# A change to a kernel

A Trainium2 kernel in raw Bass. Each change is traced through the code before it is run; then its result is given, and at the end why.

## The inputs

From the reference program:

~~~python
kernel_name = 'mk_early_fusion_d1_tok_img768_r4_7822e2'
~~~

The reference program's inputs, by name, type and shape:

~~~text
x: float32 [32, 3, 224, 224]
txt: float32 [32, 128, 192]
L0_tok_W_lin: float32 [192, 768]
L0_tok_b_lin: float32 [192]
L0_tok_cls_token: float32 [1, 192]
L0_attn_qkv_w: float32 [3, 192, 192]
L0_attn_c_proj_w: float32 [192, 192]
L0_ffn_shared_gate: float32 [192, 384]
L0_ffn_shared_up: float32 [192, 384]
L0_ffn_shared_down: float32 [384, 192]
L0_ffn_routed_gate: float32 [3, 192, 384]
L0_ffn_routed_up: float32 [3, 192, 384]
L0_ffn_routed_down: float32 [3, 384, 192]
L0_ffn_router_w: float32 [192, 3]
L0_ffn_routing_bias: float32 [3]
~~~

## The kernel

This version passes the check below. Parts that the changes do not touch are left out, as marked.

~~~python
from contextlib import ExitStack
import concourse.bass as bass
from concourse import mybir
F32 = mybir.dt.float32
F32R = mybir.dt.float32r
I32 = mybir.dt.int32
ALU = mybir.AluOpType
ACT = mybir.ActivationFunctionType
AX_X = mybir.AxisListType.X
BATCH, CHANNELS, IMAGE = 32, 3, 224
GRID = 14
PATCH = IMAGE // GRID
PATCH_DIM = CHANNELS * PATCH * PATCH
PATCHES = GRID * GRID
TXT, DIM = 128, 192
HEADS, HEAD_DIM = 12, 16
EXPERTS, INNER = 3, 384
FFNS = EXPERTS + 1
TOKENS = 1 + PATCHES + TXT
LN_EPS, RMS_EPS, ATTN_SCALE = 1e-5, 1.1920928955078125e-07, 0.12
RSQRT_MAGIC = 0x5F3759DF
RSQRT_STEPS = 8
CUBIC_GAIN = 8 / 3
ROOT_GAIN = 2 * CUBIC_GAIN
P = 128
H = 64
KT = PATCH_DIM // P
FIRST = 2
ROW_TILES = -(-(BATCH - FIRST) * PATCHES // P)
OPENING_TILES = 6
DOUBLE_TURNS = 12
TILES = 3
SEEN = 1 + PATCHES
# ... lines 34 to 37 left out
COLS = 2 * P + COLS2
COLS1 = COLS - P
TILE_AT = [0, P, 2 * P]
TILE_COLS = [P, P, COLS2]
QK = 2 * DIM
REST = DIM - P
WIDE = DIM + REST
BLOCKS = DIM // H
PAIRS = HEADS // 2
GROUP = 4
GROUPS = HEADS // GROUP
SLOT = 32
SQUARE = 2 * HEAD_DIM + 2
HALF_V = DIM // 2
QV = DIM + HALF_V
P_LAST = COLS
P_MID = COLS + COLS2
P_COLS = P_MID + COLS1
W_QKV, W_PROJ = 0, 3 * DIM
W_ROWS = 4 * DIM
R_COLS = EXPERTS + EXPERTS % 2
CHUNKS = INNER // P
UNITS = FFNS * CHUNKS
SUMS = 2
ROUTED = UNITS - CHUNKS
HIGH_AT = GROUP * (2 * COLS - P + COLS2)
EARLY_HIGH = 7
SPLIT_AT = [0, 4, 8, 10, 11, 12]
QKV_BANK = [6, 0, 2]
N2_BANK = [3, 0, 1]
VALUE_BANK = [2, 3, 0]
KEEP_BANK = [6, 7, 2, 3, 6, 7]
XT_BANK, YT_BANK, EMBED_BANK, ROUTER_BANK, ROUTE_BANK, PROJ_BANK, DOWN_BANK = 6, 6, 2, 0, 7, 0, 4
SPLIT_PARTS = len(SPLIT_AT) - 1
START_EMBED_BANK, START_XT_BANK, START_YT_BANK = [EMBED_BANK, 4], [XT_BANK, 4], 4
START_STEP_BANK = [0, 6]
START_QKV_BANK = [QKV_BANK, [0, 4, 2]]
START_SCORE_BANK = [0, 4]
START_KEEP_BANK = [KEEP_BANK, [6, 7, 4, 5, 6, 7]]
class Signal:
    def __init__(self, sem, per_batch):
        self.sem, self.per_batch = sem, per_batch
    def at(self, batch, count):
        return self.per_batch * batch + count
def later(batch):
    return not (isinstance(batch, int) and batch == 0)
def build(nc, kept_rows, kept_weights, xp, x_first, txt, w_tok, bias, w_a, w_b, w_ffn, w_route, w_down, b_router, rot_cos, rot_sin,
          mask, identity, out):
    with ExitStack() as ctx:
        def sb(name, shape, dt=F32):
            return ctx.enter_context(nc.sbuf_tensor(name, shape, dt))
        def under(name, shape, *others):
            with nc.sbuf_tensor(name, shape, F32) as first:
                pass
            return first, *(sb(other, like, dt) for other, like, dt in others)
        def signal(name, per_batch):
            return Signal(ctx.enter_context(nc.semaphore(name)), per_batch)
        def f32(view):
            return view.bitcast(F32)
# ... lines 97 to 126 left out
        residual = sb("residual", [P, TILES, DIM])
        qt = sb("qt", [P, PAIRS, COLS], F32R)
        kt = sb("kt", [P, PAIRS, COLS], F32R)
        probs, qk_split, _, h_high, _ = under(
            "probs", [P, HEADS, P_COLS], ("qk_split", [P, TILES * 2 * PAIRS, HEAD_DIM, 2, 2], F32R),
            ("before_high", [P, HIGH_AT - TILES * 2 * QK], F32), ("h_high", [P, UNITS, COLS], F32R),
            ("behind_high", [P, HEADS * P_COLS - HIGH_AT - UNITS * COLS], F32))
        y_cols = sb("y_cols", [P, GROUPS, COLS])
        y_wide = sb("y_wide", [P, TILES, WIDE])
        row_sum = sb("row_sum", [P, TILES, HEADS])
        h1 = sb("h1", [P, TILES, DIM])
        stats2 = sb("stats2", [P, TILES, 6])
        mean_var2 = sb("mean_var2", [P, TILES, 2])
        rstd2 = sb("rstd2", [P, 4, TILES])
        xt2 = sb("xt2", [P, BLOCKS, 2, COLS], F32R)
        route_e = sb("route_e", [P, TILES * P])
        route = sb("route", [P, 8, TILES, EXPERTS])
        tanh_g = sb("tanh_g", [P, 2, COLS])
        gated = sb("gated", [P, 2, COLS])
        ht, h_low = under("ht", [P, UNITS, COLS], ("h_low", [P, UNITS, COLS], F32R))
        weight_cols = sb("weight_cols", [P, EXPERTS, COLS])
        out_cols = sb("out_cols", [P, 2, COLS])
        o = sb("o", [P, TILES, DIM])
        squares = sb("squares", [P, 2 * TILES * PAIRS, SQUARE])
        warm = sb("warm", [P, TILES])
        first_bias = squares[:].rearrange("p a b -> p (a b)")[:, 0:QK].rearrange("p (t d) -> p t d", t=2)
        wide = rows[:].rearrange("p t b a d -> p t (b a d)")[:, :, 0:WIDE]
        ps = ctx.enter_context(nc.psum_tensor("ps", [P, 8, 512], F32))
        GATE, UP = (2, 4, 6), (3, 5, 7)
        s_const = ctx.enter_context(nc.semaphore("constants_loaded"))
        s_bias = ctx.enter_context(nc.semaphore("bias_rows_loaded"))
        s_txt0 = ctx.enter_context(nc.semaphore("first_text_loaded"))
        s_x0 = ctx.enter_context(nc.semaphore("first_image_loaded"))
        s_x1 = ctx.enter_context(nc.semaphore("second_image_loaded"))
        s_step = [ctx.enter_context(nc.semaphore(f"patch_step_{j}_loaded")) for j in range(2)]
        s_first_embedded = ctx.enter_context(nc.semaphore("first_images_embedded"))
        s_rows_high = ctx.enter_context(nc.semaphore("rows_high"))
        s_main = ctx.enter_context(nc.semaphore("n1_main_applied"))
        s_ffn_high = ctx.enter_context(nc.semaphore("ffn_high"))
        s_v1 = ctx.enter_context(nc.semaphore("second_v_evicted"))
        s_tok = ctx.enter_context(nc.semaphore("embed_weights_loaded"))
        s_rows = ctx.enter_context(nc.semaphore("raw_rows_loaded"))
        s_ffn = [ctx.enter_context(nc.semaphore(f"raw_ffn_{j}_loaded")) for j in range(SPLIT_PARTS)]
        s_down = ctx.enter_context(nc.semaphore("raw_down_loaded"))
        s_rows_split = ctx.enter_context(nc.semaphore("rows_split"))
        s_ffn_split = ctx.enter_context(nc.semaphore("ffn_split"))
        s_clear = ctx.enter_context(nc.semaphore("buffers_cleared"))
        s_power = ctx.enter_context(nc.semaphore("power_kept"))
        s_halve = ctx.enter_context(nc.semaphore("identity_rounded"))
        s_down_high = ctx.enter_context(nc.semaphore("down_high"))
        s_down_low = ctx.enter_context(nc.semaphore("down_low"))
        x_loaded = signal("x_loaded", 16)
        txt_loaded = signal("txt_loaded", 32)
        hidden_loaded = signal("hidden_loaded", 32)
        rows_stored = signal("rows_stored", 16)
        res_copied = signal("res_copied", 16)
        stored = signal("stored", 32)
        o_copied = signal("o_copied", 16)
        weights_stored = signal("weights_stored", 16)
        weights_loaded = signal("weights_loaded", 16)
        qk_doubled = [signal(f"qk_doubled_{m}", 48) for m in range(PAIRS)]
        embedded = signal("embedded", 1)
        n1_turned = signal("n1_turned", 2)
        qkv_done = signal("qkv_done", TILES)
        qk_turned = signal("qk_turned", 2 * GROUPS)
        score_done = signal("score_done", 2 * PAIRS)
        value_done = signal("value_done", GROUPS)
        y_turned = signal("y_turned", 1)
        yt_turned = signal("yt_turned", 2)
        proj_done = signal("proj_done", 2)
        n2_turned = signal("n2_turned", BLOCKS)
        unit_done = signal("unit_done", UNITS)
        down_done = signal("down_done", 2)
        out_turned = signal("out_turned", 1)
# ... lines 201 to 208 left out
        qt_kept = signal("qt_kept", GROUPS)
        exp_done = signal("exp_done", 2 * PAIRS)
        y_kept = signal("y_kept", GROUPS)
        yt_hi = signal("yt_hi", 2)
# ... lines 213 to 217 left out
        h_weighted = signal("h_weighted", ROUTED)
        shared_low = signal("shared_low", CHUNKS)
        routed_low = signal("routed_low", ROUTED)
        tanh_done = signal("tanh_done", UNITS)
# ... lines 222 to 232 left out
        kt_kept = signal("kt_kept", GROUPS)
        masked = signal("masked", 2 * PAIRS)
        y_ready = signal("y_ready", 1)
        yt_lo = signal("yt_lo", 2)
# ... lines 237 to 242 left out
        gate_used = signal("gate_used", UNITS)
        h_ready = signal("h_ready", UNITS)
        summed = signal("summed", SUMS)
        stats_chain = signal("stats_chain", 1)
        rms_chain = signal("rms_chain", TILES + RSQRT_STEPS)
        row_chain = signal("row_chain", 2)
        stats2_chain = signal("stats2_chain", 1)
        pick_chain = signal("pick_chain", 7)
        out_chain = signal("out_chain", 2)
        def shaped(view, dims, offset=0):
            return bass.AP(view.tensor, view.offset + offset, [list(view.ap[0]), *dims])
        def split_part(t, high):
            q_at, k_at = (0, 2) if high else (2, 0)
            return shaped(qk_split[:], [[2 * DIM + k_at - q_at, 2], [4, DIM // 2], [1, 2]], 2 * t * 2 * DIM + q_at)
        def rotated_part(t):
            return shaped(rotated[:], [[DIM, 2], [2, DIM // 2], [1, 2]], t * QK)
        def squares_of(t):
            return shaped(squares[:], [[PAIRS * SQUARE, 2], [SQUARE, PAIRS], [1, 2 * HEAD_DIM]], t * HEADS * SQUARE)
        def qkv_part(t, at, width, bank=QKV_BANK):
            return ps[:, bank[t]:bank[t] + 2, at:at + width]
        raw = probs[:].rearrange("p a b -> p (a b)")
        raw_a, raw_b = raw[:, 0:W_ROWS], raw[:, W_ROWS:2 * W_ROWS]
        raw_r = raw[:, 2 * W_ROWS:2 * W_ROWS + BLOCKS * R_COLS].rearrange("p (b c) -> p b c", c=R_COLS)
        in_ht = shaped(ht[:], [[BLOCKS * P, SPLIT_AT[3]], [P, BLOCKS], [1, P]])
        raw_f = [in_ht[:, SPLIT_AT[j]:SPLIT_AT[j + 1]] for j in range(3)]
        raw_f += [shaped(spare[:], [[BLOCKS * P, 1], [P, BLOCKS], [1, P]]) for spare in (tanh_g, gated)]
        x1_at = 2 * W_ROWS + BLOCKS * R_COLS
        start_x = [raw[:, at:at + KT * SEEN].rearrange("p (j c) -> p j c", c=SEEN) for at in (x1_at, x1_at + KT * SEEN)]
        step_at = x1_at + 2 * KT * SEEN
        step_x = (raw[:, step_at:step_at + 2 * KT * P].rearrange("p (t j c) -> p t j c", t=2, c=P), x_s[:])
        start_h = (residual, h0)
        raw_rest = shaped(weight_cols[:], [[REST, UNITS], [1, REST]])
        block = ctx.enter_context(nc.Block())
        tile_rows = kept_rows.rearrange("(s p) d -> s p d", p=P)
        weight_rows = kept_weights.rearrange("e (t p) -> p (e t)", p=P)
        weight_spread = bass.AP(kept_weights.tensor, kept_weights.offset, [[0, P], [TILES * P, EXPERTS], [1, COLS]])
        batch_rows = kept_rows[0:(BATCH - FIRST) * PATCHES].rearrange("(b n) d -> b n d", n=PATCHES)
        def turns(engine, turn):
            at, double, single = OPENING_TILES, 2, 2 + DOUBLE_TURNS
            turn(1, at, 1, True, True, True, True, True)
            with engine.Fori(0, DOUBLE_TURNS) as j:
                turn(j + double, 2 * j + at + 1, 2, True, True, True, True, True)
            at += 1 + 2 * DOUBLE_TURNS
            left = ROW_TILES - at
            with engine.Fori(0, left) as j:
                turn(j + single, j + at, 1, True, True, True, True, True)
            for i in range(single + left, BATCH + 1):
                turn(i, ROW_TILES, 0, i < BATCH, i + 2 < BATCH, i + 1 < BATCH, i < BATCH, True)
        @block.sync
        def _(sp):
# ... lines 293 to 318 left out
            def store_rows(at, n, held=embed_rows):
                sp.wait_ge(rows_added.sem, rows_added.at(at, n))
                for t in range(n):
                    sp.dma_start(tile_rows[at + t], held[:, t, :]).then_inc(rows_stored.sem, 16)
            def load_hidden(b, stored):
                sp.wait_ge(n1_applied.sem, n1_applied.at(b - 1, 1))
                sp.wait_ge(res_copied.sem, res_copied.at(b - 2, 16))
                sp.wait_ge(rows_stored.sem, rows_stored.at(stored - 1, 16))
                sp.dma_start(h0[1:P, 0, :], batch_rows[b - FIRST, 0:P - 1, :]).then_inc(hidden_loaded.sem, 16)
                sp.dma_start(h0[0:SEEN1, 1, :], batch_rows[b - FIRST, P - 1:PATCHES, :]).then_inc(hidden_loaded.sem, 16)
                sp.dma_start(h0[SEEN1:P, 1, :], txt[b, 0:TXT1, :]).then_inc(txt_loaded.sem, 16)
                sp.dma_start(h0[0:REAL2, 2, :], txt[b, TXT1:TXT, :]).then_inc(txt_loaded.sem, 16)
            def double_q(m):
                kept = m % 2
                sp.dma_start(f32(qt[1 - kept:P:2, m, :]), f32(qt[kept:P:2, m, :])).then_inc(qk_doubled[m].sem, 16)
            def double_k(m):
                kept, done = m % 2, qk_doubled[m].sem
                sp.dma_start(f32(kt[1 - kept:P:4, m, :]), f32(kt[kept + 2:P:4, m, :])).then_inc(done, 16)
                sp.dma_start(f32(kt[3 - kept:P:4, m, :]), f32(kt[kept:P:4, m, :])).then_inc(done, 16)
            def double_group(g, b, q):
                sp.wait_ge(kt_kept.sem, kt_kept.at(b, g + 1))
                if q:
                    sp.wait_ge(qt_kept.sem, qt_kept.at(b, g + 1))
                for m in (2 * g, 2 * g + 1):
                    if q:
                        double_q(m)
                    double_k(m)
            def store_out(b):
                sp.wait_ge(summed.sem, summed.at(b, SUMS))
                sp.dma_start(out[b, 0:2 * P, :].rearrange("(t p) d -> p t d", p=P), o[:, 0:2, :]).then_inc(stored.sem, 16)
                sp.dma_start(out[b, 2 * P:TOKENS, :], o[0:REAL2, 2, :]).then_inc(stored.sem, 16)
                sp.wait_ge(stored.sem, stored.at(b, 32))
            def spread_weights(b):
                sp.wait_ge(pick_chain.sem, pick_chain.at(b, 7))
                sp.dma_start(weight_rows, route[:, 6].rearrange("p t e -> p (t e)"), allow_slow_non_contiguous=True).then_inc(weights_stored.sem, 16)
                if later(b):
                    sp.wait_ge(h_weighted.sem, h_weighted.at(b - 1, ROUTED))
                sp.wait_ge(weights_stored.sem, weights_stored.at(b, 16))
                sp.dma_start(weight_cols[:], weight_spread).then_inc(weights_loaded.sem, 16)
            def turn(i, at, N, D, T, L, A, F):
                b0, b1, b2, b3 = i + 2, i + 1, i, i - 1
                sp.wait_ge(h1_ready.sem, h1_ready.at(b3, 1))
                if later(b3):
                    store_out(b3 - 1)
                sp.dma_start(o[:], h1[:]).then_inc(o_copied.sem, 16)
                spread_weights(b3)
                if L:
                    if A:
                        sp.wait_ge(h1_ready.sem, h1_ready.at(b2, 1))
                    sp.wait_ge(hidden_loaded.sem, hidden_loaded.at(b1 - FIRST, 32))
                    sp.wait_ge(txt_loaded.sem, txt_loaded.at(b1 - 1, 32))
                    sp.dma_start(residual[:], h0[:]).then_inc(res_copied.sem, 16)
                if T:
                    load_hidden(b0, at)
                if L:
                    for g in range(GROUPS):
                        double_group(g, b1, g > 0)
                if N:
                    store_rows(at, N)
            def double_all(b):
                for g in range(GROUPS):
                    double_group(g, b, True)
            store_rows(0, 2)
            double_all(0)
# ... lines 383 to 396 left out
        def _(pe):
            def mm(dst, lhs, rhs, first, last):
                return nc.tensor.matmul(dst, lhs, rhs, start=first, stop=last)
            def turned(dst, src, n):
                return nc.tensor.transpose(dst, src, ident[0:n, 0:n])
            def tile_cols(t):
                return slice(TILE_AT[t], TILE_AT[t] + TILE_COLS[t])
            def split_by_rows(dst, act_t, cols, w0, w1):
                w = slice(w0, w1)
                dst = dst[0:cols.stop - cols.start]
                mm(dst, act_t[:, 0, cols], wa_hi[:, w], True, False)
                mm(dst, act_t[:, 0, cols], wa_lo[:, w], False, False)
                mm(dst, act_t[:, 1, cols], wa_hi[:, w], False, False)
                mm(dst, act_t[:, 2, cols], wb[:, w], False, False)
                return mm(dst, act_t[:, 3, cols], wb[:, w], False, True)
            def turn_wide(half, wide, bank, done):
                for t in range(TILES):
                    n = TILE_COLS[t]
                    last = turned(ps[:, bank + half, tile_cols(t)], wide[0:n, t, half * P:half * P + P], n)
                last.then_inc(done.sem, 1)
            def embed_first(x, bank):
                for t, n in enumerate((P, SEEN1)):
                    for j in range(KT):
                        last = mm(ps[0:n, bank, t * DIM:(t + 1) * DIM], x[:, j, t * P:t * P + n],
                                  w_tok_s[:, j, :], j == 0, j == KT - 1)
                last.then_inc(s_first_embedded, 1)
            def embed_tile(t, x, bank):
                for j in range(KT):
                    last = mm(ps[:, bank, t * DIM:(t + 1) * DIM], x[:, t, j, :], w_tok_s[:, j, :], j == 0, j == KT - 1)
                last.then_inc(embedded.sem, 1)
            def embed(at, n):
                pe.wait_ge(x_loaded.sem, x_loaded.at(at - 4 + n, 0))
                for t in range(n):
                    embed_tile(t, x_s, EMBED_BANK)
            def unit(k, b, at, D, A):
                if k == 0:
                    pe.wait_ge(xt2_hi.sem, xt2_hi.at(b, BLOCKS))
                    pe.wait_ge(xt2_lo.sem, xt2_lo.at(b, BLOCKS))
                    if D:
                        pe.wait_ge(rows_added.sem, rows_added.at(at, 0))
                    if A:
                        pe.wait_ge(qt_kept.sem, qt_kept.at(b + 1, 2))
                        pe.wait_ge(kt_kept.sem, kt_kept.at(b + 1, 2))
                elif k == 1:
                    if later(b):
                        pe.wait_ge(summed.sem, summed.at(b - 1, SUMS))
                elif k == 2:
                    if A:
                        pe.wait_ge(qt_kept.sem, qt_kept.at(b + 1, GROUPS))
                    pe.wait_ge(route_seen.sem, route_seen.at(b, 1))
                else:
                    pe.wait_ge(h_ready.sem, h_ready.at(b, k - 2))
                for j in range(BLOCKS):
                    for w, x in ((0, 0), (0, 1), (1, 0)):
                        first, last = j + w + x == 0, j == BLOCKS - 1 and w == 1
                        mm(ps[:, GATE[k % 3], 0:COLS], wf[0:H, k, j, w, :], xt2[0:H, j, x, :], first, last)
                        done = mm(ps[:, UP[k % 3], 0:COLS], wf[H:P, k, j, w, :], xt2[H:P, j, x, :], first, last)
                done.then_inc(unit_done.sem, 1)
            def score(n, b, F):
                p = n // 2
                if n:
                    pe.wait_ge(exp_done.sem, exp_done.at(b, n))
                elif F:
                    pe.wait_ge(route_exp.sem, route_exp.at(b - 1, 1))
                if n % 2 == 0:
                    pe.wait_ge(qk_doubled[p].sem, qk_doubled[p].at(b, 48))
                score_products(n, 0)
            def score_products(n, bank):
                p = n // 2
                for j in range(2):
                    r = slice(H * j, H * j + H)
                    if n % 2 == 0:
                        mm(ps[:, bank + j, 0:COLS], kt[r, p, 0:P], qt[r, p, :], True, True)
                    else:
                        last = mm(ps[:, bank + j, 0:COLS1], kt[r, p, P:2 * P], qt[r, p, P:COLS], True, True)
                if n % 2 == 0:
                    for j in range(2):
                        r = slice(H * j, H * j + H)
                        last = mm(ps[0:COLS2, bank + j, P_LAST:P_MID], kt[r, p, tile_cols(2)], qt[r, p, tile_cols(2)], True, True)
                last.then_inc(score_done.sem, 1)
            def start_score(n):
# ... lines 478 to 484 left out
            def value(g, b, F):
                if g == 0:
                    pe.wait_ge(v_kept.sem, v_kept.at(b, TILES))
                    if F:
                        pe.wait_ge(h_ready.sem, h_ready.at(b - 1, UNITS - 2))
                elif g == 2:
                    pe.wait_ge(exp_done.sem, exp_done.at(b, 2 * PAIRS))
                pe.wait_ge(masked.sem, masked.at(b, 4 * g + 4))
                for t in range(TILES):
# ... lines 494 to 500 left out
            def norm1_turn(b, F, bank=XT_BANK):
                pe.wait_ge(n1_applied.sem, n1_applied.at(b, 1))
                if F:
                    pe.wait_ge(h_ready.sem, h_ready.at(b - 2, UNITS))
                for half in range(2):
                    turn_wide(half, wide, bank, n1_turned)
            def y_to_rows(b):
                pe.wait_ge(y_kept.sem, y_kept.at(b, GROUPS))
                for t in range(TILES):
                    n = TILE_COLS[t]
                    for g in range(GROUPS):
                        last = turned(ps[0:n, t, g * P:(g + 1) * P], y_cols[:, g, tile_cols(t)], P)
                last.then_inc(y_turned.sem, 1)
            def project_qkv(t, b, A, bank=QKV_BANK):
# ... lines 515 to 522 left out
            def y_to_cols(b, F, bank=YT_BANK):
                pe.wait_ge(y_ready.sem, y_ready.at(b, 1))
                if F:
                    pe.wait_ge(h_ready.sem, h_ready.at(b - 1, UNITS))
                for half in range(2):
                    turn_wide(half, y_wide, bank, yt_turned)
# ... lines 529 to 536 left out
            def norm2_turn(b):
                for t in range(TILES):
                    pe.wait_ge(n2_applied.sem, n2_applied.at(b, t + 1))
                    for j in range(BLOCKS):
                        n = TILE_COLS[t]
                        x = rows[0:n, t, j].rearrange("p a d -> p (a d)")
                        last = turned(ps[:, N2_BANK[j], tile_cols(t)], x, n)
                        if t == TILES - 1:
                            last.then_inc(n2_turned.sem, 1)
# ... lines 546 to 555 left out
            def qk_tile(n, t, bank):
                c, at = TILE_COLS[t], (2 * t + n % 2) * PAIRS + n // 2 * 2
                x = qk_split[0:c, at:at + 2].rearrange("p h d s b -> p (h d s b)")
                return nc.tensor.transpose(ps[:, bank, tile_cols(t)].bitcast(F32R), x, ident_r[0:c, 0:c])
            def qk_group(n, bank):
                for t in range(TILES):
                    last = qk_tile(n, t, bank)
                last.then_inc(qk_turned.sem, 1)
            def first_groups(b, bank=KEEP_BANK):
                for t in range(TILES):
                    pe.wait_ge(qk_lo.sem, qk_lo.at(b, t + 1))
                    for n in range(2):
                        last = qk_tile(n, t, bank[n])
                        if t == TILES - 1:
                            last.then_inc(qk_turned.sem, 1)
            def router(b):
                pe.wait_ge(xt2_hi.sem, xt2_hi.at(b, BLOCKS))
                pe.wait_ge(xt2_lo.sem, xt2_lo.at(b, BLOCKS))
                for j in range(BLOCKS):
                    for x in range(2):
                        last = mm(ps[0:R_COLS, ROUTER_BANK, 0:COLS], wr[:, j, :], xt2[:, j, x, :],
                                  j + x == 0, j + x == BLOCKS)
                last.then_inc(router_done.sem, 1)
            def route_turn(b, A):
                pe.wait_ge(route_exp.sem, route_exp.at(b, 1))
                if A:
                    pe.wait_ge(kt_kept.sem, kt_kept.at(b + 1, GROUPS))
                for t in range(TILES):
                    last = mm(ps[:, ROUTE_BANK, t * P:t * P + R_COLS], route_e[0:H, t * P:(t + 1) * P], ident[0:H, 0:R_COLS],
                              True, True)
                last.then_inc(route_turned.sem, 1)
            def wait_low(k, b, A):
                if k < CHUNKS:
                    pe.wait_ge(shared_low.sem, shared_low.at(b, k + 1))
                else:
                    pe.wait_ge(routed_low.sem, routed_low.at(b, k - CHUNKS + 1))
            def down_main(units, b, A):
                for k in units:
                    if k == 0 and not later(b):
                        pe.wait_ge(s_down_low, 2)
                    wait_low(k, b, A)
                    acc = ps[:, DOWN_BANK, 0:COLS]
                    mm(acc, w_down_hi[:, k, :], h_low[:, k, :], k == 0, False)
                    mm(acc, w_down_lo[:, k, :], h_high[:, k, :], False, False)
                    last = mm(acc, w_down_hi[:, k, :], h_high[:, k, :], False, k == UNITS - 1)
                    if k == UNITS - 1:
                        last.then_inc(down_done.sem, 1)
            def down_rest(units, b, A):
                for k in units:
                    wait_low(k, b, A)
                    w = w_down_rest[:, k].rearrange("p s c -> p (s c)")
                    mm(ps[:, DOWN_BANK + 1, 0:COLS], w, h_low[:, k, :], k == 0, False)
                    last = mm(ps[:, DOWN_BANK + 1, 0:COLS], w, h_high[:, k, :], False, k == UNITS - 1)
                    if k == UNITS - 1:
                        last.then_inc(down_done.sem, 1)
            def out_turn(b):
                pe.wait_ge(out_kept.sem, out_kept.at(b, 1))
                for t in range(TILES):
                    for a in range(2):
                        at = (2 * (t % 2) + a) * P
                        last = turned(ps[0:TILE_COLS[t], DOWN_BANK + t // 2, at:at + P], out_cols[:, a, tile_cols(t)], P)
                last.then_inc(out_turned.sem, 1)
            def turn(i, at, N, D, T, L, A, F):
                b0, b1, b2, b3 = i + 2, i + 1, i, i - 1
                for k in range(UNITS):
                    unit(k, b3, at, D, A)
                    if k == 0:
                        route_turn(b3, A)
                    if A:
                        score(k, b2, F)
                if A:
                    for g in range(GROUPS):
                        value(g, b2, F)
                if L:
                    norm1_turn(b1, F)
                if A:
                    y_to_rows(b2)
                down_main(range(0, 1), b3, A)
                if L:
                    for t in range(TILES):
                        project_qkv(t, b1, A)
                    pe.wait_ge(v_kept.sem, v_kept.at(b1, 1))
                if A:
                    y_to_cols(b2, F)
                down_main(range(1, 5), b3, A)
                if A and L:
                    pe.wait_ge(v_kept.sem, v_kept.at(b1, 2))
                if A:
                    project_y(b2)
                if N:
                    pe.wait_ge(v_kept.sem, v_kept.at(b1, 3))
                    embed(at, N)
                down_main(range(5, 9), b3, A)
                down_rest(range(0, 6), b3, A)
                if A:
                    norm2_turn(b2)
                down_main(range(9, UNITS), b3, A)
                down_rest(range(6, UNITS), b3, A)
                if L:
                    first_groups(b1)
                    for n in range(2, 2 * GROUPS):
                        qk_turn(n, b1, at, N)
                out_turn(b3)
                if A:
                    router(b2)
            def start_qk_turn(n, b):
                bank = START_KEEP_BANK[b][n]
                if n == 4:
                    pe.wait_ge(qt_kept.sem, qt_kept.at(b, 1))
                elif n == 5:
                    pe.wait_ge(kt_kept.sem, kt_kept.at(b, 1))
                qk_group(n, bank)
# ... lines 668 to 690 left out
            for t in range(TILES):
# ... lines 692 to 694 left out
                project_qkv(t, 1, False, START_QKV_BANK[1])
            for n in range(2 * PAIRS):
                start_score(n)
                if n == 0:
# ... lines 699 to 724 left out
        def _(act):
            def copy(dst, src):
                return nc.scalar.activation(dst, src, ACT.Copy)
            def by_pair(view):
                return view.rearrange("p a (c d) -> p a c d", d=2 * HEAD_DIM)
            def scaled(dst, src, coef, t):
                return nc.scalar.activation(dst, src, ACT.Identity, bias=coef[:, 3, t:t + 1], scale=coef[:, 0, t:t + 1])
            def tanh(k, b):
                act.wait_ge(unit_done.sem, unit_done.at(b, k + 1))
                if k >= 2:
                    act.wait_ge(gate_used.sem, gate_used.at(b, k - 1))
                nc.scalar.activation(tanh_g[:, k % 2, :], ps[:, GATE[k % 3], 0:COLS], ACT.Tanh,
                                     scale=0.5).then_inc(tanh_done.sem, 1)
            def exp(n, b, bank=0):
# ... lines 739 to 744 left out
                nc.scalar.activation(dst, src, ACT.Exp, scale=ATTN_SCALE / ROOT_GAIN ** 2).then_inc(exp_done.sem, 1)
            def keep_high(h, dst, bank, turned, b, done):
                act.wait_ge(turned.sem, turned.at(b, h + 1))
                copy(dst, ps[:, bank, 0:COLS]).then_inc(done.sem, 1)
            def keep_y(g, b):
                act.wait_ge(value_done.sem, value_done.at(b, g + 1))
                copy(y_cols[:, g, :], ps[:, VALUE_BANK[g], 0:COLS]).then_inc(y_kept.sem, 1)
            def round_h(units, b):
                for k in units:
                    if k < CHUNKS:
                        act.wait_ge(h_ready.sem, h_ready.at(b, k + 1))
                    else:
                        act.wait_ge(h_weighted.sem, h_weighted.at(b, k - CHUNKS + 1))
                    copy(h_high[:, k, :], ht[:, k, :]).then_inc(h_rounded.sem, 1)
            def turn(i, at, N, D, T, L, A, F):
                b0, b1, b2, b3 = i + 2, i + 1, i, i - 1
                for k in range(UNITS):
                    if F:
                        tanh(k, b3)
                    if A:
                        exp(k, b2)
# ... lines 766 to 779 left out
                if A:
                    keep_y(0, b2)
                    keep_y(1, b2)
                    round_h(range(0, CHUNKS), b3)
                    keep_y(2, b2)
                if L:
                    for h in range(2):
                        keep_high(h, xt[:, 2 * h, :], XT_BANK + h, n1_turned, b1, xt_hi)
                round_h(range(CHUNKS if A else 0, EARLY_HIGH), b3)
                if L:
                    for t in range(TILES):
# ... lines 791 to 800 left out
                if A and not L:
                    for h in range(2):
                        keep_high(h, xt[:, 2 * h, :], YT_BANK + h, yt_turned, b2, yt_hi)
                round_h(range(EARLY_HIGH, UNITS), b3)
                if A:
                    act.wait_ge(n2_ready.sem, n2_ready.at(b2, 1))
# ... lines 807 to 809 left out
                if L:
                    for t in range(TILES):
                        act.wait_ge(rot_ready.sem, rot_ready.at(b1, t + 1))
                        copy(split_part(t, True), rotated_part(t)).then_inc(qk_hi.sem, 1)
                if A:
                    for j in range(BLOCKS):
                        keep_high(j, xt2[:, j, 0, :], N2_BANK[j], n2_turned, b2, xt2_hi)
                act.wait_ge(down_done.sem, down_done.at(b3, 2))
                copy(out_cols[:], ps[:, DOWN_BANK:DOWN_BANK + 2, 0:COLS]).then_inc(out_kept.sem, 1)
                if L:
# ... lines 820 to 851 left out
            def start_qk_high(b):
                for t in range(TILES):
                    act.wait_ge(rot_ready.sem, rot_ready.at(b, t + 1))
                    copy(split_part(t, True), rotated_part(t)).then_inc(qk_hi.sem, 1)
            def start_keep_q(g, b):
                act.wait_ge(qk_turned.sem, qk_turned.at(b, 2 * g + 1))
                twice = shaped(ps[:], [[0, 2], [1, COLS]], START_KEEP_BANK[b][2 * g] * 512)
                copy(qt[:, 2 * g:2 * g + 2, :], twice).then_inc(qt_kept.sem, 1)
# ... lines 860 to 880 left out
            for t in range(TILES):
                start_keep_qkv(t, 1)
            for n in range(2 * PAIRS):
                exp(n, 0, START_SCORE_BANK[n % 2])
            for g in range(GROUPS):
# ... lines 886 to 911 left out
        def _(pool):
            def mask_last(p, b):
                pool.wait_ge(exp_done.sem, exp_done.at(b, 2 * p + 1))
                d = probs[0:REAL2, 2 * p:2 * p + 2, P_LAST:P_MID]
                nc.gpsimd.tensor_tensor(d, d, shaped(causal[0:REAL2], [[0, 2], [1, COLS2]]), ALU.mult).then_inc(masked.sem, 1)
            def mask_full(p, b):
                pool.wait_ge(exp_done.sem, exp_done.at(b, 2 * p + 2))
                d = shaped(probs[:], [[P_COLS, 2], [P_MID, 2], [1, P]], 2 * p * P_COLS)
                nc.gpsimd.tensor_tensor(d, d, shaped(causal[:], [[0, 2], [0, 2], [1, P]]), ALU.mult).then_inc(masked.sem, 1)
            def inverse_root(b, moments, mv, coef, root, ready):
                pool.wait_ge(moments.sem, moments.at(b, 1))
                nc.gpsimd.tensor_tensor(coef[:, 1, :], mv[:, :, 1], power[:, 0, :], ALU.add).then_inc(root.sem, 1)
                pool.wait_ge(root.sem, root.at(b, 1))
                nc.gpsimd.tensor_tensor(coef[:, 0, :], coef[:, 1, :], power[:, 1, :], ALU.pow).then_inc(root.sem, 1)
                pool.wait_ge(root.sem, root.at(b, 2))
                nc.gpsimd.tensor_tensor(coef[:, 2, :], mv[:, :, 0], coef[:, 0, :], ALU.mult).then_inc(root.sem, 1)
                pool.wait_ge(root.sem, root.at(b, 3))
                nc.gpsimd.tensor_tensor(coef[:, 3, :], coef[:, 2, :], power[:, 2, :], ALU.mult).then_inc(ready.sem, 1)
            def weigh(units, b):
                for k in units:
                    if k == CHUNKS:
                        pool.wait_ge(weights_loaded.sem, weights_loaded.at(b, 16))
                    pool.wait_ge(h_ready.sem, h_ready.at(b, k + 1))
                    nc.gpsimd.tensor_tensor(ht[:, k, :], ht[:, k, :], weight_cols[:, k // CHUNKS - 1, :],
                                            ALU.mult).then_inc(h_weighted.sem, 1)
            def low_h(k, b):
                pool.wait_ge(h_rounded.sem, h_rounded.at(b, k + 1))
                nc.gpsimd.tensor_tensor(h_low[:, k, :], ht[:, k, :], f32(h_high[:, k, :]), ALU.subtract).then_inc(routed_low.sem, 1)
            def turn(i, at, N, D, T, L, A, F):
                for p in range(PAIRS):
                    if A:
                        mask_last(p, i)
                        mask_full(p, i)
                    if L and p == 2:
                        inverse_root(i + 1, n1_moments, mean_var, rstd, n1_root, n1_ready)
                    if p > 2:
                        weigh(range(2 * p - 3, 2 * p - 1), i - 1)
                weigh(range(2 * PAIRS - 3, UNITS), i - 1)
                if A:
                    for k in range(CHUNKS, UNITS):
                        low_h(k, i - 1)
                    inverse_root(i, n2_moments, mean_var2, rstd2, n2_root, n2_ready)
            for n, value in enumerate((LN_EPS, -0.5, -1.0)):
                nc.gpsimd.memset(power[:, n, :], value).then_inc(s_power, 1)
            pool.wait_ge(s_power, 3)
            for b in range(2):
                inverse_root(b, n1_moments, mean_var, rstd, n1_root, n1_ready)
            for p in range(PAIRS):
                mask_last(p, 0)
                mask_full(p, 0)
            inverse_root(0, n2_moments, mean_var2, rstd2, n2_root, n2_ready)
            turns(pool, turn)
        @block.vector
        def _(dve):
            v = nc.vector
            def gate(k, b):
                dve.wait_ge(tanh_done.sem, tanh_done.at(b, k + 1))
                v.scalar_tensor_tensor(out=gated[:, k % 2, :], in0=tanh_g[:, k % 2, :], scalar=1.0,
                                       in1=ps[:, GATE[k % 3], 0:COLS], op0=ALU.add, op1=ALU.mult).then_inc(gate_used.sem, 1)
            def up(k, b):
                dve.wait_ge(gate_used.sem, gate_used.at(b, k + 1))
                v.tensor_tensor(ht[:, k, :], gated[:, k % 2, :], ps[:, UP[k % 3], 0:COLS], ALU.mult).then_inc(h_ready.sem, 1)
            def sum_out(b):
                dve.wait_ge(out_turned.sem, out_turned.at(b, 1))
                dve.wait_ge(o_copied.sem, o_copied.at(b, 16))
                held = [(o[:, 0:2], shaped(ps[:], [[2 * P, 2], [1, 2 * P]], DOWN_BANK * 512)),
                        (o[0:COLS2, 2:3], ps[0:COLS2, DOWN_BANK + 1:DOWN_BANK + 2, 0:2 * P])]
                for rows_o, rows_ps in held:
                    v.tensor_tensor(rows_o, rows_o, rows_ps[:, :, 0:DIM], ALU.add).then_inc(out_chain.sem, 1)
                for n, (rows_o, rows_ps) in enumerate(held):
                    dve.wait_ge(out_chain.sem, out_chain.at(b, n + 1))
                    v.tensor_tensor(rows_o[:, :, P:DIM], rows_o[:, :, P:DIM], rows_ps[:, :, DIM:2 * P],
                                    ALU.add).then_inc(summed.sem, 1)
            def low_h(k, b):
                low = shared_low if k < CHUNKS else routed_low
                dve.wait_ge(h_rounded.sem, h_rounded.at(b, k + 1))
                v.tensor_tensor(h_low[:, k, :], ht[:, k, :], f32(h_high[:, k, :]), ALU.subtract).then_inc(low.sem, 1)
            def first_sum(b, h, bank):
                dve.wait_ge(s_first_embedded, b + 1)
                for t, n in enumerate((P, SEEN1)):
                    v.tensor_tensor(h[0:n, t, :], ps[0:n, bank, t * DIM:(t + 1) * DIM],
                                    first_bias[0:n, t, :], ALU.add).then_inc(h0_ready.sem, 1)
            def embed_sum(at, n, bank=EMBED_BANK, held=embed_rows):
                dve.wait_ge(embedded.sem, embedded.at(at, n))
                v.tensor_tensor(held[:, 0:n], ps[:, bank, 0:n * DIM].rearrange("p (t d) -> p t d", t=n),
                                bias_rows[:, 0:n], ALU.add).then_inc(rows_added.sem, n)
# ... lines 998 to 1006 left out
            def keep_low(h, dst, hi, bank, high, b, low):
                dve.wait_ge(high.sem, high.at(b, h + 1))
                v.tensor_tensor(dst, ps[:, bank, 0:COLS], f32(hi), ALU.subtract).then_inc(low.sem, 1)
            half = HEAD_DIM // 2
            def norm2_low(j, b):
                keep_low(j, xt2[:, j, 1, :], xt2[:, j, 0, :], N2_BANK[j], xt2_hi, b, xt2_lo)
# ... lines 1013 to 1021 left out
            def rms_sum(t, b):
                dve.wait_ge(squared.sem, squared.at(b, t + 1))
                src = shaped(squares[:], [[SQUARE, HEADS], [1, 2], [2, HEAD_DIM + 1]], t * HEADS * SQUARE)
                dst = shaped(rms[:, 1, :], [[2, HEADS], [1, 2]], t * 2 * HEADS)
                v.tensor_reduce(dst, src, AX_X, ALU.add).then_inc(rms_chain.sem, 1)
            def rotate_add(b):
                dve.wait_ge(rot_scaled.sem, rot_scaled.at(b, TILES))
                for a in range(2):
                    r = shaped(rotated[:], [[2 * HEAD_DIM, TILES * HEADS], [1, half]], a * HEAD_DIM)
                    cr = shaped(crossed[:], [[HEAD_DIM, TILES * HEADS], [1, half]], (1 - a) * half)
                    last = v.tensor_tensor(r, r, cr, ALU.add)
                last.then_inc(rot_added.sem, 1)
# ... lines 1034 to 1049 left out
            def rms_scale(t, b):
                if t == 0:
                    dve.wait_ge(rot_added.sem, rot_added.at(b, 1))
                    dve.wait_ge(rms_chain.sem, rms_chain.at(b, TILES + RSQRT_STEPS))
                scale = shaped(rms[:, 0, :], [[2, HEADS], [0, HEAD_DIM], [1, 2]], t * 2 * HEADS)
                turning = shaped(rotated[:], [[2 * HEAD_DIM, HEADS], [2, HEAD_DIM], [1, 2]], t * QK)
                v.tensor_tensor(turning, turning, scale, ALU.mult).then_inc(rot_ready.sem, 1)
            def low_part(t, b):
                dve.wait_ge(qk_hi.sem, qk_hi.at(b, t + 1))
                v.tensor_tensor(split_part(t, False), rotated_part(t), f32(split_part(t, True)),
                                ALU.subtract).then_inc(qk_lo.sem, 1)
            def keep_k(g, b, bank=KEEP_BANK):
                dve.wait_ge(qk_turned.sem, qk_turned.at(b, 2 * g + 2))
                twice = shaped(ps[:], [[0, 2], [1, COLS]], bank[2 * g + 1] * 512)
                v.tensor_copy(kt[:, 2 * g:2 * g + 2, :], twice).then_inc(kt_kept.sem, 1)
# ... lines 1065 to 1076 left out
            def add_residual(b):
                if later(b):
                    dve.wait_ge(res_copied.sem, res_copied.at(b - 1, 16))
                    dve.wait_ge(o_copied.sem, o_copied.at(b - 1, 16))
# ... lines 1081 to 1085 left out
            def route_sum(b):
                dve.wait_ge(route_turned.sem, route_turned.at(b, 1))
                e = shaped(ps[:], [[P, TILES], [1, EXPERTS]], ROUTE_BANK * 512)
                v.tensor_scalar(route[:, 1], e, 1.0, None, ALU.add).then_inc(route_seen.sem, 1)
            def route_pick(n, b):
                s = [route[:, 2, :, e] for e in range(EXPERTS)]
                keep = [route[:, 3, :, e] for e in range(EXPERTS)]
                m = [route[:, 4, :, e] for e in range(EXPERTS)]
                if n == 0:
                    dve.wait_ge(route_seen.sem, route_seen.at(b, 1))
                    last = v.reciprocal(route[:, 2], route[:, 1])
                else:
                    dve.wait_ge(pick_chain.sem, pick_chain.at(b, n))
                if n == 1:
                    v.tensor_tensor(m[0], s[1], s[2], ALU.min)
                    v.tensor_tensor(m[1], s[1], s[0], ALU.is_gt)
                    v.tensor_tensor(m[2], s[0], s[1], ALU.min)
                    last = v.tensor_tensor(keep[1], s[1], s[2], ALU.is_ge)
                elif n == 2:
                    v.tensor_tensor(keep[0], s[0], m[0], ALU.is_ge)
                    v.tensor_tensor(keep[1], keep[1], m[1], ALU.max)
                    last = v.tensor_tensor(keep[2], s[2], m[2], ALU.is_gt)
                elif n == 3:
                    last = v.tensor_tensor(route[:, 5], route[:, 2], route[:, 3], ALU.mult)
                elif n == 4:
                    last = v.tensor_reduce(route[:, 4, :, 0], route[:, 5], AX_X, ALU.add)
                elif n == 5:
                    last = v.reciprocal(route[:, 4, :, 1], route[:, 4, :, 0])
                elif n == 6:
                    if later(b):
                        dve.wait_ge(weights_stored.sem, weights_stored.at(b - 1, 16))
                    total = shaped(route[:, 4, :, 1:2], [[EXPERTS, TILES], [0, EXPERTS]])
                    by_expert = shaped(route[:, 6], [[1, TILES], [TILES, EXPERTS]])
                    last = v.tensor_tensor(by_expert, route[:, 5], total, ALU.mult)
                last.then_inc(pick_chain.sem, 1)
            def turn(i, at, N, D, T, L, A, F):
                b0, b1, b2, b3 = i + 2, i + 1, i, i - 1
                if later(b3):
                    sum_out(b3 - 1)
                for k in range(UNITS):
                    gate(k, b3)
                    up(k, b3)
                    if k == 0:
                        route_sum(b3)
                        for n in range(3):
                            route_pick(n, b3)
                    if k == 1:
                        for n in range(3, 7):
                            route_pick(n, b3)
                    if k == 2 and L:
                        dve.wait_ge(txt_loaded.sem, txt_loaded.at(b1 - 1, 32))
                        dve.wait_ge(hidden_loaded.sem, hidden_loaded.at(b1 - FIRST, 32))
                        moments(h0, stats, stats_chain, b1, rstd, mean_var, n1_moments)
                for k in range(CHUNKS if A else UNITS):
                    low_h(k, b3)
                if L:
                    for h in range(2):
                        keep_low(h, xt[:, 2 * h + 1, :], xt[:, 2 * h, :], XT_BANK + h, xt_hi, b1, xt_lo)
                if A:
                    divide_rows(b2)
                if L:
                    rotate(0, b1)
                    rotate(1, b1)
                    rms_sum(0, b1)
                    rotate(2, b1)
# ... lines 1151 to 1183 left out
            def split_ffn(j):
                u = slice(SPLIT_AT[j], SPLIT_AT[j + 1])
                dve.wait_ge(s_ffn_high, j + 1)
                v.tensor_tensor(wf[:, u, :, 1, :], raw_f[j], f32(wf[:, u, :, 0, :]), ALU.subtract).then_inc(s_ffn_split, 1)
            def start_rotate(b):
                for t in range(TILES):
                    rotate(t, b)
                    rms_sum(t, b)
                for n in range(RSQRT_STEPS):
                    rms_step(n, b)
            def start_scale(b):
                rotate_add(b)
                for t in range(TILES):
                    rms_scale(t, b)
# ... lines 1198 to 1264 left out
def kernel(x, txt, L0_tok_W_lin, L0_tok_b_lin, L0_tok_cls_token, L0_attn_qkv_w, L0_attn_c_proj_w,
# ... lines 1266 to 1280 left out
    bias = np.tile(b_lin, (P, 2, 2, 1))
    bias[0, 0, 0] = cls
    qkv = np.asarray(L0_attn_qkv_w).transpose(2, 0, 1).reshape(DIM, 3 * DIM)
    q, k = (qkv[:, a * DIM:(a + 1) * DIM].reshape(DIM, PAIRS, 2, HEAD_DIM).transpose(0, 1, 3, 2).reshape(DIM, DIM)
            for a in range(2))
    v = qkv[:, 2 * DIM:]
# ... lines 1287 to 1289 left out
    ups = np.concatenate([np.asarray(L0_ffn_shared_up)[None], np.asarray(L0_ffn_routed_up)], axis=0)
    w_ffn = np.stack([gates, ups]).reshape(2, FFNS, BLOCKS, H, CHUNKS, P).transpose(0, 3, 1, 4, 2, 5)
    w_ffn = w_ffn.reshape(P, UNITS, BLOCKS, P)
    w_route = np.concatenate([np.asarray(L0_ffn_router_w), np.zeros((DIM, R_COLS - EXPERTS), np.float32)], axis=1)
    w_route = w_route.reshape(BLOCKS, H, R_COLS).transpose(1, 0, 2)
    w_route = np.concatenate([w_route, w_route], axis=0)
    b_router = np.concatenate([np.asarray(L0_ffn_routing_bias), np.zeros(R_COLS - EXPERTS, np.float32)])
    downs = np.concatenate([np.asarray(L0_ffn_shared_down)[None], np.asarray(L0_ffn_routed_down)], axis=0)
    w_down = downs.reshape(UNITS, P, DIM).transpose(1, 0, 2)
# ... lines 1299 to 1316 left out
    for name, a in sent.items():
        a = np.ascontiguousarray(a)
        arrays[f"in_{name}"] = a
        args[name] = nc.dram_tensor(f"in_{name}", a.shape, mybir.dt.from_np(a.dtype), kind="ExternalInput").ap()
    out = nc.dram_tensor("out_0", (BATCH, TOKENS, DIM), F32, kind="ExternalOutput").ap()
    kept_rows = nc.dram_tensor("kept_rows", (ROW_TILES * P, DIM), F32, kind="Internal").ap()
    kept_weights = nc.dram_tensor("kept_weights", (EXPERTS, TILES * P), F32, kind="Internal").ap()
    build(nc, kept_rows=kept_rows, kept_weights=kept_weights, out=out, **args)
    r = run_bass_kernel_spmd(nc, [arrays], core_ids=[0])
    return r.results[0]["out_0"]
~~~

## The check

Each version is built for the chip and then run in the instruction-level simulator with its race detector on. The run must end, and the outputs must be finite and agree with the reference within bounds. A version can fail by a data race, a semaphore race, a deadlock, NaN or inf, wrong values, a read of memory that it has not written, or a refusal by the build. The simulator fills memory that was never written with NaN and refuses most reads of bytes that still belong to an earlier tile.

## Change 1, to the kernel above

~~~diff
--- before.py
+++ after.py
@@ -62,6 +62,7 @@
 ROUTED = UNITS - CHUNKS
 HIGH_AT = GROUP * (2 * COLS - P + COLS2)
 EARLY_HIGH = 7
+WEIGHTS_UNIT = 4
 SPLIT_AT = [0, 4, 8, 10, 11, 12]
 QKV_BANK = [6, 0, 2]
 N2_BANK = [3, 0, 1]
@@ -145,6 +146,7 @@
         gated = sb("gated", [P, 2, COLS])
         ht, h_low = under("ht", [P, UNITS, COLS], ("h_low", [P, UNITS, COLS], F32R))
         weight_cols = sb("weight_cols", [P, EXPERTS, COLS])
+        weight_held = sb("weight_held", [EXPERTS * TILES, P])
         out_cols = sb("out_cols", [P, 2, COLS])
         o = sb("o", [P, TILES, DIM])
         squares = sb("squares", [P, 2 * TILES * PAIRS, SQUARE])
@@ -182,6 +184,8 @@
         res_copied = signal("res_copied", 16)
         stored = signal("stored", 32)
         o_copied = signal("o_copied", 16)
+        weights_turned = signal("weights_turned", 1)
+        weights_held = signal("weights_held", 1)
         weights_stored = signal("weights_stored", 16)
         weights_loaded = signal("weights_loaded", 16)
         qk_doubled = [signal(f"qk_doubled_{m}", 48) for m in range(PAIRS)]
@@ -258,6 +262,7 @@
             return shaped(rotated[:], [[DIM, 2], [2, DIM // 2], [1, 2]], t * QK)
         def squares_of(t):
             return shaped(squares[:], [[PAIRS * SQUARE, 2], [SQUARE, PAIRS], [1, 2 * HEAD_DIM]], t * HEADS * SQUARE)
+        weights_at = ps[0:EXPERTS * TILES, UP[WEIGHTS_UNIT % 3], COLS:COLS + P]
         def qkv_part(t, at, width, bank=QKV_BANK):
             return ps[:, bank[t]:bank[t] + 2, at:at + width]
         raw = probs[:].rearrange("p a b -> p (a b)")
@@ -274,7 +279,7 @@
         raw_rest = shaped(weight_cols[:], [[REST, UNITS], [1, REST]])
         block = ctx.enter_context(nc.Block())
         tile_rows = kept_rows.rearrange("(s p) d -> s p d", p=P)
-        weight_rows = kept_weights.rearrange("e (t p) -> p (e t)", p=P)
+        weight_rows = kept_weights.rearrange("e (t p) -> (e t) p", p=P)
         weight_spread = bass.AP(kept_weights.tensor, kept_weights.offset, [[0, P], [TILES * P, EXPERTS], [1, COLS]])
         batch_rows = kept_rows[0:(BATCH - FIRST) * PATCHES].rearrange("(b n) d -> b n d", n=PATCHES)
         def turns(engine, turn):
@@ -349,8 +354,8 @@
                 sp.dma_start(out[b, 2 * P:TOKENS, :], o[0:REAL2, 2, :]).then_inc(stored.sem, 16)
                 sp.wait_ge(stored.sem, stored.at(b, 32))
             def spread_weights(b):
-                sp.wait_ge(pick_chain.sem, pick_chain.at(b, 7))
-                sp.dma_start(weight_rows, route[:, 6].rearrange("p t e -> p (t e)"), allow_slow_non_contiguous=True).then_inc(weights_stored.sem, 16)
+                sp.wait_ge(weights_held.sem, weights_held.at(b, 1))
+                sp.dma_start(weight_rows, weight_held[:]).then_inc(weights_stored.sem, 16)
                 if later(b):
                     sp.wait_ge(h_weighted.sem, h_weighted.at(b - 1, ROUTED))
                 sp.wait_ge(weights_stored.sem, weights_stored.at(b, 16))
@@ -584,6 +589,9 @@
                     last = mm(ps[:, ROUTE_BANK, t * P:t * P + R_COLS], route_e[0:H, t * P:(t + 1) * P], ident[0:H, 0:R_COLS],
                               True, True)
                 last.then_inc(route_turned.sem, 1)
+            def weights_turn(b):
+                pe.wait_ge(pick_chain.sem, pick_chain.at(b, 7))
+                turned(weights_at, route[:, 6].rearrange("p t e -> p (t e)"), P).then_inc(weights_turned.sem, 1)
             def wait_low(k, b, A):
                 if k < CHUNKS:
                     pe.wait_ge(shared_low.sem, shared_low.at(b, k + 1))
@@ -621,6 +629,8 @@
                     unit(k, b3, at, D, A)
                     if k == 0:
                         route_turn(b3, A)
+                    if k == WEIGHTS_UNIT:
+                        weights_turn(b3)
                     if A:
                         score(k, b2, F)
                 if A:
@@ -944,12 +954,12 @@
                         mask_full(p, i)
                     if L and p == 2:
                         inverse_root(i + 1, n1_moments, mean_var, rstd, n1_root, n1_ready)
-                    if p > 2:
-                        weigh(range(2 * p - 3, 2 * p - 1), i - 1)
-                weigh(range(2 * PAIRS - 3, UNITS), i - 1)
-                if A:
-                    for k in range(CHUNKS, UNITS):
-                        low_h(k, i - 1)
+                for units in (range(CHUNKS, EARLY_HIGH), range(EARLY_HIGH, UNITS)):
+                    weigh(units, i - 1)
+                    if A:
+                        for k in units:
+                            low_h(k, i - 1)
+                if A:
                     inverse_root(i, n2_moments, mean_var2, rstd2, n2_root, n2_ready)
             for n, value in enumerate((LN_EPS, -0.5, -1.0)):
                 nc.gpsimd.memset(power[:, n, :], value).then_inc(s_power, 1)
@@ -1112,12 +1122,15 @@
                 elif n == 5:
                     last = v.reciprocal(route[:, 4, :, 1], route[:, 4, :, 0])
                 elif n == 6:
-                    if later(b):
-                        dve.wait_ge(weights_stored.sem, weights_stored.at(b - 1, 16))
                     total = shaped(route[:, 4, :, 1:2], [[EXPERTS, TILES], [0, EXPERTS]])
                     by_expert = shaped(route[:, 6], [[1, TILES], [TILES, EXPERTS]])
                     last = v.tensor_tensor(by_expert, route[:, 5], total, ALU.mult)
                 last.then_inc(pick_chain.sem, 1)
+            def hold_weights(b):
+                dve.wait_ge(weights_turned.sem, weights_turned.at(b, 1))
+                if later(b):
+                    dve.wait_ge(weights_stored.sem, weights_stored.at(b - 1, 16))
+                v.tensor_copy(weight_held[:], weights_at).then_inc(weights_held.sem, 1)
             def turn(i, at, N, D, T, L, A, F):
                 b0, b1, b2, b3 = i + 2, i + 1, i, i - 1
                 if later(b3):
@@ -1132,6 +1145,8 @@
                     if k == 1:
                         for n in range(3, 7):
                             route_pick(n, b3)
+                    if k == WEIGHTS_UNIT:
+                        hold_weights(b3)
                     if k == 2 and L:
                         dve.wait_ge(txt_loaded.sem, txt_loaded.at(b1 - 1, 32))
                         dve.wait_ge(hidden_loaded.sem, hidden_loaded.at(b1 - FIRST, 32))
~~~

### Trace

1. The diff, in order.
- `WEIGHTS_UNIT = 4`, a constant.
- `weight_held`, SBUF [9, 128] fp32, 512 bytes a partition.
- Semaphores `weights_turned` and `weights_held`, one count a batch each.
- `weights_at`: PSUM partitions 0-8, bank `UP[4 % 3]` = 5, columns COLS to COLS+128.
- `weight_rows`: the DRAM view becomes "(e t) p".
- `spread_weights`: waits on `weights_held` and stores `weight_held`.
- `weights_turn`: a PE transpose of `route[:, 6]`, placed between unit 4 and score 4.
- Pool: `weigh` moves behind the mask loop; `weigh` and `low_h` run over units 3-6, then 7-11.
- `route_pick(6)`: loses its `weights_stored` wait.
- `hold_weights`: a DVE copy of `weights_at` to `weight_held` after `up(4)`.

2. Shapes. TOKENS = 1+196+128 = 325, so columns past 256 number 69. COLS2 is unprinted; even 70 gives COLS = 326 and COLS+P = 454, inside 512. The transpose has stationary [128, 9], moving identity [128, 128] and output [9, 128], one bank. Output is fp32 like the input. The 4-byte DVE read of PSUM into SBUF is legal. The SBUF total cannot be formed from the printed lines, and growth is 512 bytes.

3. Is the row order right? `by_expert` has `[[1, TILES], [TILES, EXPERTS]]`, so the value for (t, e) sits at flat index 3e+t. Flattening "p t e" keeps the nine positions, so transposed row 3e+t holds expert e, tile t. The DRAM view "(e t) p" puts row 3e+t at offset (3e+t)*128, which `weight_spread` reads as e*384 + column. The values agree.

4. The removed wait. `route_pick(6)` for batch b overwrites `route[:, 6]`, now read by PE in batch b-1. On DVE, `hold_weights(b-1)` waits for `weights_turned.at(b-1, 1)` earlier in the same stream, so that read has completed. The overwrite of `weight_held` waits for `weights_stored.at(b-1, 16)`, which covers the earlier DMA. For b = 0 there is no earlier reader. SP waits for `weights_held` before its first read.

5. DRAM reuse. The store for b must not meet the spread load of b-1. The b-1 load precedes `weigh` through `weights_loaded`, then the rounding, low parts, down products, `out_turned`, and `sum_out(b-1)`, which DVE runs before `hold_weights(b)`. The semaphore chain covers it.

6. Could the new waits deadlock? PE at unit 4 needs `pick_chain` 7, made by DVE after `up(1)`, which needs units 0 and 1 only. DVE's hold needs that transpose and SP's previous store. SP needs the hold. DVE's k = 2 wait on hidden rows of b1 is served by SP's previous turn, since `load_hidden` loads i+2. No cycle appears in the printed lines; part of ACT's turn is left out.

7. The Pool reorder. `low_h(3)` to `low_h(6)` need `h_rounded` 4 to 7. ACT produces these in `round_h(range(CHUNKS, EARLY_HIGH))`, needing `h_weighted` 1 to 4, all issued before the first `low_h`. Units 7-11 then follow `round_h(range(EARLY_HIGH, UNITS))` on ACT. PE's `down_main(range(1, 5))` needs `routed_low` 1 and 2 only. Masks no longer sit behind `weigh`, and `h_ready` does not depend on it. Without A, Pool does only `weigh` and DVE does every low part. The aliased `ht`/`h_low` bytes are guarded by `h_rounded` as each is rewritten. Counts still rise in unit order.

8. Who else uses bank 5 when the transpose writes it? Unit 1 used it, and unit 4 starts after `h_ready.at(b, 2)`, so `up(1)` is finished. `sum_out` of the previous batch read banks 4 and 5, and unit 1 waited for `summed`. Unit 4 fills bank 5 columns 0 to COLS, closing with `unit_done` = 5 in the batch. The transpose clears written-bits, but unit 4's accumulation is complete and data stays. The remaining reader is `up(4)`.

9. Is `up(4)` ordered with the transpose? `up(4)` waits for `gate_used` 5, from `tanh_done` 5, from `unit_done` 5. `unit_done` is attached to the last matmul of unit 4, before the transpose. The transpose waits for `pick_chain` 7, which DVE issues before gate(2), and so not for `up(4)`. `hold_weights` waits for `weights_turned` only after `up(4)`. Neither access waits for the other. Columns differ (0 to COLS against COLS onward), but bank 5 and partitions 0-8 are shared. The Trainium skill's PSUM page says a TensorE write and a VectorE access to one bank and quadrant collide even at disjoint columns, and asks for semaphores by bank.

10. The opposite end: unit 7 is the next writer of bank 5 (7 % 3 = 1). Its wait is `h_ready.at(b, 5)`, raised by `up(4)`. `hold_weights` comes after `up(4)` on DVE and raises only `weights_held`, which PE never awaits. So unit 7 may write bank 5 while the hold reads it. Unit 6 waits for `h_ready` 4, which adds nothing, and score 6 waits for exp, on ACT. This repeats every turn, including i = 32.

11. Is overlap in time likely? After unit 4 the transpose follows at once, while `up(4)` still needs a tanh and a gate. Unit 7 comes after units 5 and 6, of 18 matmuls each, while the hold is one short copy behind `up(4)`. In usual timing neither pair overlaps, so a detector that counts only simultaneous accesses, or only shared bytes, would stay silent.

12. Weighing. Row order, reuse, Pool order and waits close. Two same-bank pairs on PE and DVE stay without a semaphore: transpose against `up(4)`, met first, and hold against unit 7. No bytes overlap, so values would be right in the simulator. The forecast is a reported bank conflict, with a pass the near alternative if conflicts are judged by time.

Verdict before the run: it fails with a data race (chance of passing: 45 in 100).

### Result

The version failed with a data race.

~~~text
PsumBankConflict: PSUM bank conflict (core 0): DVE READ(ps) and the earlier PE WRITE(ps) both use PSUM bank 5, partitions 0-31, and nothing orders them: the earlier instruction is PE instruction #391 and engine DVE is only synchronized with PE instructions through #390.
Prior Instruction I-1053 :  PE Matmult wait:S[pick_chain]>=7 out=[dt.float32@ps_set+2886:[[4096, 9], [1, 128]]] in=[dt.float32@ident_set:[[128, 128], [1, 128]], dt.float32@route_set+54:[[72, 128], [1, 9]]] start_tensor_calc=True stop_tensor_calc=True is_transpose=True tile_size=(128, 32) tile_position=(0, 0)  update:S[weights_turned]++1
Current Instruction I-7052 : DVE TensorTensor wait:S[gate_used]>=5 out=[dt.float32@ht_set+1304:[[3912, 128], [1, 326]]] in=[dt.float32@gated_set:[[652, 128], [1, 326]], dt.float32@ps_set+2560:[[4096, 128], [1, 326]]] op=AluOpType.mult  update:S[h_ready]++1
~~~

## Trying a fix

Steps 8 to 10 of the trace hold the fault. PE instruction #391 is the transpose, DVE is synchronized through #390, unit 4's last matmul, and I-7052 is `up(4)`. A repair that keeps the transpose in bank 5 must order the bank at both ends: transpose against `up(4)`, and `hold_weights` against unit 7.

~~~diff
--- before.py
+++ after.py
@@ -452,4 +452,6 @@
                 else:
                     pe.wait_ge(h_ready.sem, h_ready.at(b, k - 2))
+                    if k == WEIGHTS_UNIT:
+                        weights_turn(b)
                 for j in range(BLOCKS):
                     for w, x in ((0, 0), (0, 1), (1, 0)):
@@ -630,6 +632,4 @@
                     if k == 0:
                         route_turn(b3, A)
-                    if k == WEIGHTS_UNIT:
-                        weights_turn(b3)
                     if A:
                         score(k, b2, F)
@@ -1138,4 +1138,6 @@
                 for k in range(UNITS):
                     gate(k, b3)
+                    if k == WEIGHTS_UNIT:
+                        hold_weights(b3)
                     up(k, b3)
                     if k == 0:
@@ -1146,6 +1148,4 @@
                         for n in range(3, 7):
                             route_pick(n, b3)
-                    if k == WEIGHTS_UNIT:
-                        hold_weights(b3)
                     if k == 2 and L:
                         dve.wait_ge(txt_loaded.sem, txt_loaded.at(b1 - 1, 32))
~~~

The transpose now follows `h_ready` 2 and precedes unit 4's matmuls, so `unit_done` 5 covers it. `gate(4)` orders the hold behind those matmuls, and `h_ready` 5 from `up(4)` now covers the hold before unit 7. Unit 4's start clears written-bits beyond COLS but not data; `score_products` already relies on that. No count changes. The waits look free of a cycle; left-out ACT lines and a hidden second fault remain the risks. Chance of passing: 88 in 100.

The patched version passed the check.

The pass confirms that the patched order raises no report and that its waits end; it was not run on a chip. It cures both pairs, though no run tested the `hold_weights` hunk alone. It gives up slack: `pick_chain` 7 now holds back unit 4's matmuls, and `up(4)` follows the hold and its wait on the previous batch's `weights_stored`. A wait on `weights_held` before unit 7 could mend that end instead.

## Why change 1 failed

The rule that decides is to order engines by PSUM bank and quadrant, whatever the columns; the check's message applies it, and the Trainium skill's PSUM page asks for it and measured wrong reads and an error on overlap. Before the change, `unit_done` and `h_ready` covered unit 4's and unit 7's uses of the bank. Whether the added accesses would overlap on a chip, with a tanh and a gate in between, was not run.

The trace in hindsight. Step 9 decided it, naming the reported pair and the missing wait. COLS is 326 in the message, above the 325 tokens and equal to step 2's even figure. The result settles step 11's doubt: the check goes by ordering and by bank, so distance in time and separate columns did not silence it. Step 11's remark on usual timing was a guess, and step 6 rested partly on ACT's left-out turn. Step 10's pair was not reported, but it follows from the code.

To carry over. When a PE write is added to spare columns of a PSUM bank that another engine also uses, check every access by another engine to the bank and quadrant. Either that access waits, directly or through a chain of waits, for a semaphore raised by the write or by a later compute instruction or drain of its engine, or the write waits likewise for one raised by the access or by a later compute instruction or drain of its engine. A signal on the matmul just before the added write does not cover it. Do the same for the new read against the bank's next writer.
